# A change to a kernel

A Trainium2 kernel in raw Bass. Each change is traced through the code before it is run; then its result is given, and at the end why.

## The inputs

From the reference program:

~~~python
kernel_name = 'mk_adaln_attn_ffn_d2_seqx_r8_2a09cc'
~~~

The reference program's inputs, by name, type and shape:

~~~text
x: float32 [32, 32, 256]
itok_B_1_198: int32 [32]
itok_B_0_7: int32 [32]
cond_1: float32 [32, 1]
itok_Bx257_0_4111: int32 [32, 257]
itok_B_37_3939: int32 [32]
L0_cond_weights: float32 [200, 32, 32]
L0_attn_ln_g: float32 [256]
L0_attn_ln_b: float32 [256]
L0_attn_Wq: float32 [256, 256]
L0_attn_bq: float32 [256]
L0_attn_Wk: float32 [256, 256]
L0_attn_bk: float32 [256]
L0_attn_Wv: float32 [256, 256]
L0_attn_bv: float32 [256]
L0_attn_Wo: float32 [256, 256]
L0_attn_bo: float32 [256]
L0_cond2_Wg: float32 [256, 1024]
L0_cond2_Wu: float32 [256, 1024]
L0_cond2_Wd: float32 [1024, 256]
L0_cond2_Ag: float32 [8, 256, 16]
L0_cond2_Bg: float32 [8, 16, 1024]
L0_cond2_Au: float32 [8, 256, 16]
L0_cond2_Bu: float32 [8, 16, 1024]
L0_cond2_Ad: float32 [8, 1024, 16]
L0_cond2_Bd: float32 [8, 16, 256]
L0_ffn_w_gate: float32 [1024, 256]
L0_ffn_w_up: float32 [1024, 256]
L0_ffn_w_down: float32 [256, 1024]
L1_cond_Wq: float32 [256, 256]
L1_cond_Wk: float32 [256, 256]
L1_cond_Wv: float32 [256, 256]
L1_cond_Wo: float32 [256, 256]
L1_attn_Wq: float32 [256, 256]
L1_attn_Wk: float32 [256, 256]
L1_attn_Wv: float32 [256, 256]
L1_attn_Wo: float32 [256, 256]
L1_attn_bank_weights: float32 [16, 4]
L1_attn_memories: float32 [4, 16, 16, 16]
L1_attn_memory_norms: float32 [4, 16, 16]
L1_cond2_Wq: float32 [256, 256]
L1_cond2_Wk: float32 [128, 256]
L1_cond2_Wv: float32 [128, 256]
L1_cond2_Wo: float32 [256, 256]
L1_cond2_q_norm_scale: float32 [32]
L1_cond2_k_norm_scale: float32 [32]
L1_cond2_k_blocks: float32 [4112, 4, 16, 32]
L1_cond2_v_blocks: float32 [4112, 4, 16, 32]
L1_ffn_Wr: float32 [16, 256]
L1_ffn_bias: float32 [16]
L1_ffn_Wg: float32 [16, 256, 128]
L1_ffn_Wu: float32 [16, 256, 128]
L1_ffn_Wd: float32 [16, 128, 256]
L1_ffn_sWg: float32 [256, 128]
L1_ffn_sWu: float32 [256, 128]
L1_ffn_sWd: float32 [128, 256]
~~~

## The kernel

This version passes the check below. Parts that the changes do not touch are left out, as marked.

~~~python
import itertools
from contextlib import ExitStack
import numpy as np
import concourse.bass as bass
from concourse import mybir
F32 = mybir.dt.float32
F32R = mybir.dt.float32r
I32 = mybir.dt.int32
U32 = mybir.dt.uint32
ALU = mybir.AluOpType
ACT = mybir.ActivationFunctionType
AXX = mybir.AxisListType.X
P = 128
B, S, D = 32, 32, 256
# ... lines 15 to 23 left out
GRP, PHD = 4, 32
# ... lines 25 to 27 left out
KVROWS = 16 * NSLOT * BLK
NGT = B + B * S // P
# ... lines 30 to 41 left out
def constants():
# ... lines 43 to 49 left out
    c["quad"] = (p[:, None] // 32 == np.arange(4)[None, :]).astype(np.float32)
# ... lines 51 to 64 left out
    c["quad16"] = c["quad"] / np.float32(16)
# ... lines 66 to 80 left out
def rows(v):
    return np.broadcast_to(v.reshape(1, -1), (P, v.size))
def layout(i):
# ... lines 84 to 97 left out
    small["bv"] = rows(i["L0_attn_bv"])
    small["temp"] = np.repeat(i["cond_1"].reshape(B // 4, 4), 32, axis=1).T
    small["qscale"], small["kscale"] = rows(i["L1_cond2_q_norm_scale"]), rows(i["L1_cond2_k_norm_scale"])
    small["rbias"] = rows(i["L1_ffn_bias"])
# ... lines 102 to 106 left out
    at, cols = {}, []
# ... lines 108 to 110 left out
        at[k] = (n, n + v.shape[1])
# ... lines 112 to 114 left out
    ints = [np.repeat(i["itok_B_1_198"].reshape(B // 4, 4), 32, axis=1).T,
            np.repeat(i["itok_B_37_3939"].reshape(B // 4, 4), 32, axis=1).T,
            rows(i["itok_B_0_7"])]
    pad = np.zeros((P, 1 + B + NSLOT), i["itok_B_37_3939"].dtype)
    pad[:B, 0] = i["itok_B_37_3939"]
    pad[:, 1:1 + B] = rows(i["itok_B_37_3939"])
# ... lines 121 to 149 left out
    kv = [i["L1_cond2_" + n].transpose(0, 2, 1, 3).reshape(KVROWS, GRP * PHD) for n in ("k_blocks", "v_blocks")]
    f["cache"] = np.concatenate(kv, axis=1)
# ... lines 152 to 158 left out
def program(nc, small_at, x_tok_d, x_feat_d, mix_table, small_d, ints_d, wA_d, wB_d, wF_d, wG_d, wL_d, wP_d,
# ... lines 160 to 164 left out
    with ExitStack() as ctx:
        sems = {}
        def sem(name):
            if name not in sems:
                sems[name] = ctx.enter_context(nc.semaphore(name))
            return sems[name]
# ... lines 171 to 177 left out
        wmid = sb("wmid", max(wA_d.shape[1] + wB_d.shape[1] + wL_d.shape[1], 6272))
        wmid_at = nc.sbuf_base - 4 * wmid.shape[1]
# ... lines 180 to 185 left out
        ps = ctx.enter_context(nc.psum_tensor("ps", [P, 8, 512], F32))
        def const(name):
            a, b = small_at[name]
            return small[:, a:b]
        def cut(t, at, n):
            return t[:, at:at + n]
        ident = const("ident")
# ... lines 193 to 206 left out
        at = [0]
# ... lines 208 to 241 left out
        blank = cut(wmid, 5504, ROW)
# ... lines 243 to 259 left out
        class Attention:
            def __init__(self, inp, w_at, in_ready, load, biased, out_to):
                self.inp, self.in_ready, self.load, self.biased, self.out_to = inp, in_ready, load, biased, out_to
                w = cut(wmid, w_at, 2048).rearrange("p (m c o) -> p m c o", m=4, c=KC)
# ... lines 264 to 355 left out
            def vector(self, dve):
                s = self.s
                for c in range(KC):
                    self.wait(dve, "k_done", c + 1)
                    for a in range(2):
                        o = kpar[:, c, a, 0:HALF]
                        par = const("parity")[:, a:a + 1]
                        if self.biased:
                            nc.vector.tensor_scalar(o, ps[:, c, :], const("bk")[:, c:c + 1], par,
# ... lines 365 to 370 left out
                def keep_values(i):
                    self.wait(dve, "v_done", i + 1)
                    v = ps[:, 4 + i, :].rearrange("p (g h a d) -> p g h a d", g=2, h=8, a=2)
                    bv = const("bv").rearrange("p (h a d) -> p h a d", h=8, a=2)
# ... lines 375 to 383 left out
                def up_to_exponent(g):
# ... lines 385 to 391 left out
                    nc.vector.scalar_tensor_tensor(o, ps[:, 4 * hf:4 * hf + 4, g4 * P:(g4 + 1) * P], scale,
                                                   const("causal").rearrange("p (b x) -> p b x", b=4),
# ... lines 394 to 407 left out
                def keep_projection(n):
                    for c in range(KC):
# ... lines 410 to 412 left out
                        if self.biased:
                            if c == 0 and n == 0:
                                dve.wait_ge(sem("ld_x_feat"), 16)
                            nc.vector.scalar_tensor_tensor(to, got, const("bo")[:, c:c + 1], to,
# ... lines 417 to 440 left out
            def scalar(self, act):
                s = self.s
                def keep_queries(n, c):
                    self.wait(act, "q_done", 2 * n + c + 1)
                    bias = const("bq")[:, c:c + 1] if self.biased else 0.0
                    nc.scalar.activation(qT[:, c, n * HALF:(n + 1) * HALF], ps[:, (4 if n else 2) + c, :], ACT.Identity,
                                         bias=bias).then_inc(s("q_kept"), 1)
                def keep_keys(c):
                    self.wait(act, "k_done", KC + c + 1)
                    for a in range(2):
                        bias = const("bk_parity")[:, 2 * c + a:2 * c + a + 1] if self.biased else 0.0
                        nc.scalar.activation(kpar[:, c, a, HALF:T], ps[:, 6 + c, :], ACT.Identity, bias=bias,
                                             scale=const("parity")[:, a:a + 1]).then_inc(s("k_kept_late"), 1)
# ... lines 454 to 458 left out
                def place(g):
# ... lines 460 to 462 left out
                    for j in range(3):
                        q = slice(32 * j, 32 * j + 32)
# ... lines 465 to 495 left out
            def gpsimd(self, pool):
                s = self.s
                for g in range(NT + 2):
                    if g >= 3:
                        self.wait(pool, "placed_last", g - 2)
                    if g < NT:
                        sc = scor[:, g % 4, :].rearrange("p (h k) -> p h k", h=NH)
                        self.wait(pool, "max_done", g + 1)
                        nc.gpsimd.tensor_tensor(sc, sc, amax[:, g, :].unsqueeze(2).to_broadcast([P, NH, S]),
                                                ALU.subtract).then_inc(s("shifted"), 1)
                    if 1 <= g <= NT:
                        pr = prob[(g - 1) % 3].rearrange("p (h k) -> p h k", h=NH)
                        self.wait(pool, "rec_done", g)
                        nc.gpsimd.tensor_tensor(pr, pr, arec[:, g - 1, :].unsqueeze(2).to_broadcast([P, NH, S]),
                                                ALU.mult).then_inc(s("normed"), 1)
                    if g >= 2:
                        q = slice(96, 128)
# ... lines 513 to 518 left out
        class Gated:
# ... lines 520 to 556 left out
            def tensor(self, pe):
# ... lines 558 to 590 left out
                def down(i):
# ... lines 592 to 600 left out
                    cols = [(self.acc(n, oc), slice(oc * P, (oc + 1) * P), not self.lora) for oc in range(KC)]
                    if self.lora:
                        cols.append((ps[:, 2, :], slice(D, D + P), True))
# ... lines 604 to 628 left out
            def x_split_vector(self, dve, n):
                s = self.s
                h = slice(n * HALF, (n + 1) * HALF)
# ... lines 632 to 635 left out
            def x_split_scalar(self, act, n):
                h = slice(n * HALF, (n + 1) * HALF)
# ... lines 638 to 652 left out
            def keep_adapters(self, dve, n):
                s = self.s
                self.wait(dve, "down_done", self.nj * (n + 1))
                nc.vector.tensor_tensor(zdown[:, :].rearrange("p (b t) -> p b t", t=S),
                                        ps[:, 2, :].rearrange("p (b t) -> p b t", t=S),
                                        admask[:, 16 * n:16 * n + 16].unsqueeze(2).to_broadcast([P, 16, S]),
                                        ALU.mult).then_inc(s("zd_ready"), 1)
            def vector(self, dve):
                s = self.s
                for n in range(2):
                    if n >= self.early:
                        self.x_split_vector(dve, n)
                    if self.lora:
                        for m in range(2):
                            self.wait(dve, "z_done", 2 * n + m + 1)
                            nc.vector.tensor_tensor(
                                zmid[2 * n + m].rearrange("p (b t) -> p b t", t=S),
                                ps[:, (0, 6)[n] + m, :].rearrange("p (b t) -> p b t", t=S),
                                admask[:, 16 * n:16 * n + 16].unsqueeze(2).to_broadcast([P, 16, S]),
# ... lines 672 to 780 left out
        def tmp(n, rows=B):
            tmp_at[0] += n
            return work[0:rows, tmp_at[0] - n:tmp_at[0]]
# ... lines 784 to 800 left out
        def row(name, n=None):
            c = const(name)[0:B, :]
            return c if n is None else c[:, 0:n]
        def prep_steps(dve):
# ... lines 805 to 821 left out
            yield 8, lambda: tt(eq, ublk.unsqueeze(1).to_broadcast([B, NU, NKEY]),
                             row("unum").unsqueeze(2).to_broadcast([B, NU, NKEY]), ALU.is_equal)
            yield 8, lambda: tt(eq, eq, tw.unsqueeze(2).to_broadcast([B, NU, NKEY]), ALU.mult)
# ... lines 825 to 835 left out
            for k, v in enumerate((wlo, whi, wval)):
                yield 1, lambda k=k, v=v: tt(spread[:, k], v.unsqueeze(1).to_broadcast([B, B, NWR]),
                                          row("seqeq").unsqueeze(2).to_broadcast([B, B, NWR]), ALU.mult)
            yield 1, lambda: tt(last32, krow[:, P:NKEY].unsqueeze(1).to_broadcast([B, 4, S]),
                             row("seqmod").unsqueeze(2).to_broadcast([B, 4, S]), ALU.mult)
# ... lines 841 to 846 left out
            for i in range(0, NGT, WT):
                shape = [P, WT, B * NWR]
                keys = key_row[:, i:i + WT].unsqueeze(2).to_broadcast(shape)
                lo, hi, val = [writer[:, k].unsqueeze(1).to_broadcast(shape) for k in range(3)]
# ... lines 851 to 860 left out
            yield 1, lambda: ts(tokpos, ints[:, NT:2 * NT], const("tok"), None, ALU.add)
            a3, k3 = [x.rearrange("p (g f) -> p g f", g=NT) for x in (ang, angk)]
            yield 1, lambda: tt(a3, tokpos.unsqueeze(2).to_broadcast([P, NT, 16]),
                             const("inv").unsqueeze(1).to_broadcast([P, NT, 16]), ALU.mult)
# ... lines 865 to 876 left out
            bw, own = const("bw_all"), const("bw_own")
# ... lines 878 to 911 left out
        pairs = cut(wmid, 4096 + 1024, NH // 2 * 32).rearrange("p (i e) -> p i e", i=NH // 2)
        lin_wq = cut(wmid, 4096, 512).rearrange("p (c o) -> p c o", c=KC)
        lin_wo = cut(wmid, 4096 + 512, 512).rearrange("p (c o) -> p c o", c=KC)
        nrc = cut(wmid, 4096 + 1024 + NH // 2 * 32, KC * NBANK * NH).rearrange("p (c m) -> p c m", c=KC)
# ... lines 916 to 940 left out
        def lin_tensor(pe):
# ... lines 942 to 949 left out
            def repeat(n, k):
# ... lines 951 to 956 left out
                q = slice(32 * r, 32 * r + 32)
                nc.tensor.matmul(ps[:, REP_BANK[k % 3], :], const("token")[q, :], sig[q, c, n * HALF:(n + 1) * HALF],
                                 start=True, stop=True).then_inc(sem("lin_repeated"), 1)
            def spread(n, x):
# ... lines 961 to 967 left out
                for i in range(2):
                    for q in range(2):
                        rows, r = slice(64 * q + 32 * c, 64 * q + 32 * c + 32), 2 * (x % 2) + i
                        mm = nc.tensor.matmul(ps[:, 2 * (x % 2) + q, i * QT:(i + 1) * QT], const("sel")[rows, r * P:(r + 1) * P],
                                              share[rows, n, :], start=True, stop=True)
# ... lines 973 to 1015 left out
        def lin_coef(dve):
# ... lines 1017 to 1019 left out
            nc.vector.tensor_reduce(cactive, const("norm_all"), AXX, ALU.add).then_inc(sem("lin_coef"), 1)
# ... lines 1021 to 1066 left out
                if u == 1:
                    lin_sigma(dve, 1, 0)
            scaled(4)
            scaled(5)
            lin_sigma(dve, 1, 1)
            scaled(6)
            scaled(7)
            shares(1)
            keep_projection(0)
            for u in range(8, 16):
                scaled(u)
            keep_projection(1)
        def lin_coef_scalar(act):
            nc.scalar.activation(rms[:, 8:12], rms[:, 8:12], ACT.Exp).then_inc(sem("lin_coef_exp"), 1)
            nc.scalar.activation(rms[:, 3:4], rms[:, 3:4], ACT.Exp).then_inc(sem("lin_coef_exp"), 1)
        def lin_first_scalar(act, c):
            act.wait_ge(sem("lin_neg"), c + 1)
            nc.scalar.activation(expo[:, c, :], neg[:, c, :], ACT.Exp).then_inc(sem("lin_exp"), 1)
        def lin_scalar(act):
            def keep_repeat(n, k):
                act.wait_ge(sem("lin_repeated"), 8 * n + k + 1)
                nc.scalar.activation(sig4[:, k, n * HALF:(n + 1) * HALF], ps[:, REP_BANK[k % 3], :], ACT.Copy)\
                    .then_inc(sem("lin_rep"), 1)
            def exponent(c):
                act.wait_ge(sem("lin_q"), 2 + c + 1)
                nc.scalar.activation(neg[:, c, :], ps[:, Q_BANK[1][c], :], ACT.Relu, scale=-1.0).then_inc(sem("lin_neg"), 1)
                act.wait_ge(sem("lin_neg"), 2 + c + 1)
                nc.scalar.activation(expo[:, c, :], neg[:, c, :], ACT.Exp, scale=-1.0).then_inc(sem("lin_exp"), 1)
            def keep_memories(n):
                for c in range(KC):
                    act.wait_ge(sem("lin_mem"), 2 * n + c + 1)
                    nc.scalar.activation(comb[:, c, n * HALF:(n + 1) * HALF], ps[:, MEM_BANK[n][c], :],
                                         ACT.Copy).then_inc(sem("lin_comb"), 1)
            for k in range(4):
                keep_repeat(0, k)
            exponent(0)
            for k in range(4, 8):
                keep_repeat(0, k)
            exponent(1)
            for k in range(3):
                keep_repeat(1, k)
            keep_memories(0)
            for k in range(3, 8):
                keep_repeat(1, k)
            keep_memories(1)
        qmask = cut(work, 0, 8192).rearrange("p (b g h t) -> p b g h t", b=B, g=GRP, h=2)
        newkv = cut(work, 8192, 2048).rearrange("p (g f) -> p g f", g=NT)
        kTs = [cut(work, a, 640).rearrange("p (b j) -> p b j", b=4) for a in (10240, 8192)]
        kv = cut(wbig, 0, NGT * 256).rearrange("p (i f) -> p i f", i=NGT)
        raw_k = cut(wmid, 5120, 1024).rearrange("p (g k f) -> p g k f", g=NT, k=GRP)
        sqr_k = cut(wmid, 1024, 1024).rearrange("p (g k f) -> p g k f", g=NT, k=GRP)
        qtok = cut(wmid, 3072, 2048).rearrange("p (g f) -> p g f", g=NT)
        raw_q = cut(work, 0, 2048).rearrange("p (g k f) -> p g k f", g=NT, k=8)
        sqr_q = cut(work, 2048, 2048).rearrange("p (g k f) -> p g k f", g=NT, k=8)
        turns_q = cut(work, 4096, 2048).rearrange("p (m g k f) -> p m g k f", m=4, g=4, k=8)
        turns_k = cut(work, 6144, 1024).rearrange("p (m g k f) -> p m g k f", m=4, g=4, k=GRP)
        tables = cut(wmid, 0, 1024).rearrange("p (u m g f) -> p u m g f", u=2, m=4, g=NT)
        pT = cut(wmid, 0, 1024).rearrange("p (b a q) -> p b a q", b=4, a=2)
        plast = cut(wmid, 1024, 256).rearrange("p (a b j) -> p a b j", a=2, b=4)
        plastT = cut(wmid, 1280, 512).rearrange("p (r a q) -> p r a q", r=2, a=2)
        vlast = cut(wmid, 1792, 1024).rearrange("p (r b f) -> p r b f", r=2, b=4)
        pex = cut(wmid, 5120, 960).rearrange("p (r a j) -> p r a j", r=3, a=2)
        page_free = MOE_COLS + wP_d.shape[1]
        masks = split_buf("masks", wbig_at, page_free, B // 4 * NKEY).rearrange("p (q j) -> p q j", q=B // 4)
        token_r = split_buf("token_rows", wbig_at, page_free + B // 4 * NKEY, P)
        assert page_free + B // 4 * NKEY + P <= wbig.shape[1]
        pst = small_buf(B * 6).rearrange("p (b x) -> p b x", b=B)
        oT = cut(wmid, 3072, 2048).rearrange("p (h t) -> p h t", h=2)
        cT = cut(work, 0, 2048).rearrange("p (c t) -> p c t", c=KC)
        page_w = cut(wpage, 0, 1024).rearrange("p (c o) -> p c o", c=KC)
        page_wo = cut(wpage, 1024, 512).rearrange("p (c o) -> p c o", c=KC)
        gsc = small_buf(KC * PHD).rearrange("p (a f) -> p a f", a=2)
        KIND = dict(q=(0, 8, raw_q, sqr_q, turns_q), k=(1, GRP, raw_k, sqr_k, turns_k))
        KV_AT, Q_AT = 0, 4
        def half_of(name, n):
            u, heads, raw, sqr, turns = KIND[name]
            g = slice(4 * n, 4 * n + 4)
            ms = rms[:, 0:64] if name == "q" else rms[:, 64:96]
            ms = ms.rearrange("p (g k) -> p g k", g=NT)[:, g, :]
            if name == "q":
                o = qtok[:, g, :].rearrange("p g (k f) -> p g k f", k=8)
            else:
                o = newkv[:, g, 0:P].rearrange("p g (k f) -> p g k f", k=GRP)
            return heads, raw[:, g], sqr[:, g], turns, ms, o, tables[:, u, :, g, :]
        def make_tables(dve):
            nc.vector.tensor_scalar(gsc[:, 0, :], const("qscale"), 1.0, None, ALU.add).then_inc(sem("page_table"), 1)
            nc.vector.tensor_scalar(gsc[:, 1, :], const("kscale"), 1.0, None, ALU.add).then_inc(sem("page_table"), 1)
            dve.wait_ge(sem("page_table"), 2)
            dve.wait_ge(sem("rope_ready"), 2)
            for u in (1, 0):
                for m, (w, at) in enumerate(((cosb, 0), (sinb, 16), (cosb, 16), (sinb, 0))):
                    nc.vector.tensor_tensor(tables[:, u, m], w, gsc[:, u:u + 1, at:at + 16].to_broadcast([P, NT, 16]),
                                            ALU.mult).then_inc(sem("page_table"), 1)
        def make_masks(dve):
            for q in range(B // 4):
                nc.vector.scalar_tensor_tensor(masks[:, q, :], const("jstep"), thr[:, q:q + 1], const("band"),
                                               ALU.subtract, ALU.min).then_inc(sem("page_table"), 1)
        def rotate(dve, name, n):
            heads, raw, sqr, turns, ms, o, tab = half_of(name, n)
            tt, i = nc.vector.tensor_tensor, n + (0 if name == "k" else 2)
            at = 7 * i
            dve.wait_ge(sem("page_raw"), i + 1)
            dve.wait_ge(sem("page_table"), 10 if name == "q" else 6)
            if n:
                dve.wait_ge(sem("page_rope"), at - 1)
            for m, f in enumerate((0, 16, 16, 0)):
                tt(turns[:, m], raw[:, :, :, f:f + 16], tab[:, m].unsqueeze(2).to_broadcast([P, 4, heads, 16]), ALU.mult)\
                    .then_inc(sem("page_rope"), 1)
            dve.wait_ge(sem("page_sqr"), i + 1)
            nc.vector.tensor_reduce(ms, sqr, AXX, ALU.add).then_inc(sem("page_ms"), 1)
            dve.wait_ge(sem("page_ms"), 2 * i + 1)
            nc.vector.tensor_scalar(ms, ms, 1.0 / PHD, 1e-6, ALU.mult, ALU.add).then_inc(sem("page_ms"), 1)
            dve.wait_ge(sem("page_rope"), at + 4)
            tt(o[:, :, :, 0:16], turns[:, 0], turns[:, 1], ALU.subtract).then_inc(sem("page_rope"), 1)
            tt(o[:, :, :, 16:32], turns[:, 2], turns[:, 3], ALU.add).then_inc(sem("page_rope"), 1)
            dve.wait_ge(sem("page_sqrt"), i + 1)
            nc.vector.reciprocal(ms, ms).then_inc(sem("page_rope"), 1)
            dve.wait_ge(sem("page_rope"), at + 7)
            tt(o, o, ms.unsqueeze(3).to_broadcast([P, 4, heads, PHD]), ALU.mult).then_inc(sem("page_rot"), 1)
        def page_tensor(pe):
            pe.wait_ge(sem("ld_wP"), 16)
            for at, cols in ((KV_AT, slice(2 * P, 4 * P)), (Q_AT, slice(0, 2 * P))):
                for g in range(NT):
                    if at == KV_AT and g % 4 == 0:
                        pe.wait_ge(sem("lin_out"), 2 + g // 2)
                    for k in range(KC):
                        mm = nc.tensor.matmul(ps[:, at + g // 2, (g % 2) * D:(g % 2 + 1) * D], xT[:, k, g * P:(g + 1) * P],
                                              page_w[:, k, cols], start=(k == 0), stop=(k == KC - 1))
                    if g % 4 == 3:
                        mm.then_inc(sem("page_proj"), 1)
            for n in range(2):
                pe.wait_ge(sem("page_rot"), n + 3)
                pe.wait_ge(sem("page_v_raw"), 2)
                for hh in range(2):
                    for g in range(4 * n, 4 * n + 4):
                        tr = nc.tensor.transpose(ps[:, 2 * hh + n, (g % 4) * P:(g % 4 + 1) * P],
                                                 qtok[:, g, hh * P:(hh + 1) * P], ident)
                    tr.then_inc(sem("page_qt"), 1)
            pe.wait_ge(sem("page_qm"), 16)
            pe.wait_ge(sem("page_table"), 10 + B // 4)
            pe.wait_ge(sem("page_token"), 1)
            def keys(q4):
                pe.wait_ge(sem(f"overlay{q4 % 4}"), 16 * 5 * (q4 // 4 + 1))
                if q4:
                    pe.wait_ge(sem("page_kT"), 2 * q4)
                for j in range(4):
                    nc.tensor.transpose(ps[:, 0, j * P:(j + 1) * P], kv[:, 4 * q4 + j, 0:P], ident)
                nc.tensor.transpose(ps[:, 1, 0:P], kv[:, B + q4, 0:P], ident).then_inc(sem("page_k"), 1)
            def scores(b):
                pe.wait_ge(sem("page_kT"), 2 * (b // 4) + 2)
                if b >= 2:
                    pe.wait_ge(sem("page_exp"), 2 * b - 2)
                j = slice(32 * (b % 4), 32 * (b % 4) + 32)
                nc.tensor.matmul(ps[:, 2 + b % 2, 0:2 * NKEY].rearrange("p (a j) -> p a j", a=2), token_r[j, :],
                                 masks[j, b // 4, :].unsqueeze(1).to_broadcast([32, 2, NKEY]), start=True, stop=False)
                for a in range(2):
                    mm = nc.tensor.matmul(ps[:, 2 + b % 2, a * NKEY:(a + 1) * NKEY],
                                          qmask[:, b, 2 * a:2 * a + 2, :, :].rearrange("p g h t -> p (g h t)"),
                                          kTs[b // 4 % 2][:, b % 4, :], start=False, stop=(a == 1))
                mm.then_inc(sem("page_scores"), 1)
            def turn(b):
                pe.wait_ge(sem("page_norm"), 2 * (b + 1))
                if b >= 2:
                    pe.wait_ge(sem("page_pT"), b - 1)
                for a in range(2):
                    tr = nc.tensor.transpose(ps[:, 4 + b % 2, a * P:(a + 1) * P], pex[:, b % 3, a, 0:P], ident)
                tr.then_inc(sem("page_turned"), 1)
            def turn_last(q4):
                if q4:
                    pe.wait_ge(sem("page_lT"), q4)
                for a in range(2):
                    tr = nc.tensor.transpose(ps[:, 6, a * P:(a + 1) * P],
                                             plast[:, a, :, :].rearrange("p b j -> p (b j)"), ident)
                tr.then_inc(sem("page_lturned"), 1)
            def values(q4):
                pe.wait_ge(sem("page_lT"), q4 + 1)
                pe.wait_ge(sem("page_pT"), 4 * q4 + 4)
                pe.wait_ge(sem("page_vlast"), q4 + 1)
                if q4:
                    pe.wait_ge(sem("page_o"), q4)
                for j in range(4):
                    for last in (True, False):
                        for g in range(GRP):
                            o = ps[32 * g:32 * g + 32, 7, 64 * j:64 * j + 64]
                            q = slice((g % 2) * 64, (g % 2) * 64 + 64)
                            v = slice(32 * g, 32 * g + 32)
                            if last:
                                nc.tensor.matmul(o, vlast[:, q4 % 2, j, v], plastT[:, q4 % 2, g // 2, q],
                                                 start=True, stop=False)
                            else:
                                mm = nc.tensor.matmul(o, kv[:, 4 * q4 + j, P:2 * P][:, v], pT[:, j, g // 2, q],
                                                      start=False, stop=True)
                mm.then_inc(sem("page_pv"), 1)
            keys(0)
            scores(0)
            for b in range(B + 2):
                if b + 1 < B:
                    scores(b + 1)
                if 1 <= b <= B:
                    turn(b - 1)
                if b % 4 == 1 and b // 4 + 1 < B // 4:
                    keys(b // 4 + 1)
                if b >= 4 and b % 4 == 0:
                    turn_last(b // 4 - 1)
                if b >= 4 and b % 4 == 1:
                    values(b // 4 - 1)
            pe.wait_ge(sem("page_o"), B // 4)
            for n in range(2):
                for c in range(KC):
                    for k in range(KC):
                        mm = nc.tensor.matmul(ps[:, 2 * c + n, :], page_wo[:, k, c * P:(c + 1) * P],
                                              oT[:, k, n * HALF:(n + 1) * HALF], start=(k == 0), stop=(k == KC - 1))
                    mm.then_inc(sem("page_wo"), 1)
        def page_vector(dve):
            tt = nc.vector.tensor_tensor
            for name in ("k", "q"):
                for n in range(2):
                    rotate(dve, name, n)
            for n in range(2):
                dve.wait_ge(sem("page_qt"), 2 * n + 1)
                for g in range(GRP):
                    nc.vector.tensor_scalar(qmask[:, 16 * n:16 * n + 16, g, 0, :],
                                            ps[:, n, :].rearrange("p (b t) -> p b t", t=S),
                                            const("quad16")[:, g:g + 1], None, ALU.mult).then_inc(sem("page_qm"), 1)
            def before(b):
                dve.wait_ge(sem("page_scores"), b + 1)
                nc.vector.tensor_reduce(pst[:, b, 0:2], ps[:, 2 + b % 2, 0:2 * NKEY].rearrange("p (a j) -> p a j", a=2),
                                        AXX, ALU.max, negate=True).then_inc(sem("page_max"), 1)
            def after(b):
                dve.wait_ge(sem("page_exp"), 2 * b + 2)
                nc.vector.reciprocal(pst[:, b, 4:6], pst[:, b, 2:4]).then_inc(sem("page_rec"), 1)
                dve.wait_ge(sem("page_rec"), b + 1)
                r = pst[:, b, 4:6].unsqueeze(2)
                if b % 4 == 0 and b:
                    dve.wait_ge(sem("page_lturned"), b // 4)
                x = pex[:, b % 3]
                tt(plast[:, :, b % 4, :], x[:, :, P:NKEY], r.to_broadcast([P, 2, S]), ALU.mult).then_inc(sem("page_norm"), 1)
                tt(x[:, :, 0:P], x[:, :, 0:P], r.to_broadcast([P, 2, P]), ALU.mult).then_inc(sem("page_norm"), 1)
            def keep(b):
                dve.wait_ge(sem("page_turned"), b + 1)
                if b % 4 == 0 and b:
                    dve.wait_ge(sem("page_pv"), b // 4)
                nc.vector.tensor_copy(pT[:, b % 4], ps[:, 4 + b % 2, 0:2 * P].rearrange("p (a q) -> p a q", a=2))\
                    .then_inc(sem("page_pT"), 1)
            for b in range(B + 2):
                if b < B:
                    before(b)
                if 1 <= b <= B:
                    after(b - 1)
                if b >= 2:
                    keep(b - 2)
            for n in range(2):
# ... lines 1319 to 1321 left out
        def page_scalar(act):
# ... lines 1323 to 1349 left out
            for n in range(2):
                act.wait_ge(sem("page_qt"), 2 * n + 2)
                for g in range(GRP):
                    nc.scalar.activation(qmask[:, 16 * n:16 * n + 16, g, 1, :],
                                         ps[:, 2 + n, :].rearrange("p (b t) -> p b t", t=S), ACT.Copy,
                                         scale=const("quad16")[:, g:g + 1]).then_inc(sem("page_qm"), 1)
            def keep_last(q4):
                act.wait_ge(sem("page_lturned"), q4 + 1)
                if q4 >= 2:
                    act.wait_ge(sem("page_pv"), q4 - 1)
                nc.scalar.activation(plastT[:, q4 % 2], ps[:, 6, 0:2 * P].rearrange("p (a q) -> p a q", a=2),
                                     ACT.Copy).then_inc(sem("page_lT"), 1)
            def keep_output(q4):
                act.wait_ge(sem("page_pv"), q4 + 1)
# ... lines 1364 to 1405 left out
        def after(n, t=work, top=[r0 + 704]):
            top[0] += n
            return cut(t, top[0] - n, n)
        both, place, own = [after(P).rearrange("p (g e) -> p g e", g=NT) for _ in range(3)]
        before = after(P)
        placef = after(2 * NT).rearrange("p (c g) -> p c g", c=2)
        ebase, dbase, n128, tiles, ahead, delta = [after(NE) for _ in range(6)]
# ... lines 1413 to 1416 left out
        homes = [(wmid, 2048 + MOE_W * k) for k in range(5)] + [(wbig, 8000 + MOE_W * k) for k in range(2)]
# ... lines 1418 to 1448 left out
        def route_tensor(pe, i):
# ... lines 1450 to 1454 left out
            for d in range(1, NT):
                nc.tensor.matmul(ps[:, 2, P + d * NE:2 * P], const("ones"), flat[:, 0:P - d * NE], start=False, stop=(d == NT - 1))
            for g in range(NT):
                mm = nc.tensor.matmul(ps[:, 2, 2 * P:2 * P + NE], const("ones"), both[:, g, :], start=(g == 0), stop=(g == NT - 1))
            mm.then_inc(sem("route_rank"), 1)
        def route_vector(dve):
            tt = nc.vector.tensor_tensor
            bc = lambda a: a.unsqueeze(2).to_broadcast([P, NT, NE])
# ... lines 1463 to 1468 left out
            link(tt(logit, ps[:, 2, 0:P].rearrange("p (g e) -> p g e", g=NT),
                    const("rbias").unsqueeze(1).to_broadcast([P, NT, NE]), ALU.add))
# ... lines 1471 to 1486 left out
            e3 = const("e16").unsqueeze(1).to_broadcast([P, NT, NE])
            tt(oh, e3, bc(bidx[:, :, 0]), ALU.is_equal).then_inc(sem("route_step"), 1)
            tt(wgt, e3, bc(bidx[:, :, 1]), ALU.is_equal).then_inc(sem("route_step"), 1)
            nc.vector.tensor_scalar(before, const("jnum")[:, 0:P], const("slot_at"), None, ALU.is_gt)\
# ... lines 1491 to 1494 left out
            e16 = const("e16")
            nc.vector.tensor_scalar(ebase, e16, float(P), None, ALU.mult).then_inc(sem("route_step"), 1)
            nc.vector.tensor_scalar(dbase, e16, -float(P), float(P * (NE - 1)), ALU.mult, ALU.add).then_inc(sem("route_step"), 1)
            tt(pairs_lt, e16.unsqueeze(1).to_broadcast([P, NE, NE]), e16.unsqueeze(2).to_broadcast([P, NE, NE]), ALU.is_lt)\
# ... lines 1499 to 1509 left out
            over_experts = lambda a: a.unsqueeze(1).to_broadcast([P, NT, NE])
# ... lines 1511 to 1515 left out
            link(tt(steps7, n128.unsqueeze(2).to_broadcast([P, NE, 7]), e16[:, 1:8].unsqueeze(1).to_broadcast([P, NE, 7]),
                    ALU.is_gt))
            link(nc.vector.tensor_reduce(tiles, steps7, AXX, ALU.add))
            link(tt(pairs_lt, pairs_lt, tiles.unsqueeze(1).to_broadcast([P, NE, NE]), ALU.mult))
# ... lines 1520 to 1528 left out
        def over_vector(dve):
# ... lines 1530 to 1535 left out
            by_tile = lambda a: a.unsqueeze(1).to_broadcast([P, NOVER, NE])
            number = const("e16")[:, 0:NOVER].unsqueeze(2).to_broadcast([P, NOVER, NE])
# ... lines 1538 to 1541 left out
            link(tt(over_t, over_oh, by_tile(const("e16")), ALU.mult))
            link(nc.vector.tensor_reduce(jw, over_t, AXX, ALU.add))
            link(ts(jw, jw, float(P), const("slot_at"), ALU.mult, ALU.add))
# ... lines 1545 to 1632 left out
        def experts_gpsimd(pool):
            send = nc.gpsimd.indirect_dma_start
            by = lambda rows: bass.IndirectOffsetOnAxis(ap=rows.bitcast(U32), axis=0)
# ... lines 1636 to 1661 left out
                got.append(cut(wbig, base, k * n).rearrange("p (k n) -> p k n", k=k))
                base += k * n
            return got
        ag, au, wguA, wdA, bd = weights(0, (KC, P), (KC, P), (2 * KC + 2, HID), (HID // P, D + P), (1, D))
        wguB, wdB = weights(wF_d.shape[1], (2 * KC, HID), (HID // P, D))
        shared = w_high[:, NE - LOW, :]
        wguE, wdE = [shared[:, a:a + n * w].rearrange("p (k n) -> p k n", k=n) for a, n, w in ((0, 2 * KC, P), (2 * D, 1, D))]
        lora = {"first": [ag, au], "down_second": bd[:, 0, :]}
        state = {}
        def prep_vector(first):
            def run(dve, i):
                if "prep" not in state:
                    state["prep"] = prep_run(dve)
                state["prep"](PREP[first + i])
            return run
        def prep_tensor(pe, i):
            if i != SPREAD_UNIT:
                return
            pe.wait_ge(sem("prep_step"), N_SPREAD)
            nc.tensor.transpose(ps[:, 3, 0:B], krow[:, 0:P], ident[0:B, 0:B])
            nc.tensor.matmul(ps[:, 3, B:NGT], last32.rearrange("p q j -> p (q j)"), row("seqdiv"), start=True, stop=True)
            nc.tensor.matmul(ps[:, 3, 64:64 + 3 * B * NWR], row("ones"), spread.rearrange("p k b s -> p (k b s)"),
                             start=True, stop=True).then_inc(sem("prep_spread"), 1)
        def angles_scalar(act, i):
            if i != 15:
                return
            act.wait_ge(sem("prep_step"), N_PREP)
            nc.scalar.activation(sinb.rearrange("p g f -> p (g f)"), ang[:, :], ACT.Sin).then_inc(sem("rope_ready"), 1)
            nc.scalar.activation(cosb.rearrange("p g f -> p (g f)"), angc[:, :], ACT.Sin).then_inc(sem("rope_ready"), 1)
            lin_coef_scalar(act)
        def gather(dst, table, rows, bound=None):
            return nc.gpsimd.indirect_dma_start(
                dst, None, table, bass.IndirectOffsetOnAxis(ap=rows.bitcast(U32), axis=0),
                **({} if bound is None else {"bounds_check": bound, "oob_is_err": False}))
        def cached_rows(pool, i):
            if i == 0:
                pool.wait_ge(sem("ffn_z_done"), 4)
                pool.wait_ge(sem("prep_step"), N_SPREAD + 3)
            for t in range(i * B // UNITS, (i + 1) * B // UNITS):
                gather(kv[:, t, :], cache, key_rowi[:, t:t + 1]).then_inc(sem("cached"), 16)
        ffn_a = Gated([], xT, wguA, wdA, HID // P, ("att_out", 0), "ld_wF", ("att_pv_done", NT), ("att_pv_done", NT),
                      lora=lora, out_to=yT, extra_tensor=prep_tensor, extra_vector=prep_vector(0))
        ffn_b = Gated([ffn_a], yT, wguB, wdB, HID // P, ("ffn_out", 0), "ld_wG", ("ffn_up_done", 15), ("ffn_down_done", 15),
                      add=True, out_to=xT, extra_vector=prep_vector(UNITS), extra_scalar=angles_scalar, extra_gpsimd=cached_rows)
        ffn_a.following, ffn_b.early = ffn_b, 1
        moe = Gated([ffn_a, ffn_b], cT, wguE, wdE, 1, ("page_out", 0), "ld_wE", ("page_pv", B // 4), ("page_pv", B // 4),
                    add=True, out_to=xT, extra_tensor=route_tensor, before_vector=route_vector, before_scalar=route_scalar,
                    splits=(xs_e, gus_e, dns_e))
        block = ctx.enter_context(nc.Block())
        @block.sync
        def _(sp):
            sp.dma_start(ints[:, :], ints_d).then_inc(sem("ld_ints"), 16)
            sp.dma_start(x_tok.rearrange("p g f -> p (g f)"), x_tok_d).then_inc(sem("ld_x_tok"), 16)
            sp.dma_start(small[:, 0:n_early], small_d[:, 0:n_early]).then_inc(sem("ld_early"), 16)
            for pair in range(NT // 2):
                sp.wait_ge(sem(f"mix_gather{pair}"), 32)
                if pair == 1:
                    sp.dma_start(wmid[:, 0:2048], wA_d).then_inc(sem("ld_wA"), 16)
            sp.dma_start(small[:, n_early:], small_d[:, n_early:]).then_inc(sem("ld_small"), 16)
            sp.dma_start(xT.rearrange("p c t -> p (c t)"), x_feat_d).then_inc(sem("ld_x_feat"), 16)
            n = wF_d.shape[1]
            sp.dma_start(wbig[:, 0:n], wF_d).then_inc(sem("ld_wF"), 16)
            sp.dma_start(wbig[:, n:n + wG_d.shape[1]], wG_d).then_inc(sem("ld_wG"), 16)
            sp.dma_start(wmid[:, 2048:4096], wB_d).then_inc(sem("ld_late"), 16)
            sp.dma_start(wmid[:, 4096:4096 + wL_d.shape[1]], wL_d).then_inc(sem("ld_late"), 16)
            sp.dma_start(wrt[:, :], wR_d).then_inc(sem("ld_late"), 16)
            sp.wait_ge(sem("att_out"), ATT_TOTAL["out"])
            sp.dma_start(sorted_d.rearrange("(t p) f -> p t f", p=P),
                         blank.unsqueeze(1).to_broadcast([P, N_TILE, ROW])).then_inc(sem("sorted_blank"), 16)
            sp.wait_ge(sem("ffn_out"), 8)
            sp.dma_start(wpage, wP_d).then_inc(sem("ld_wP"), 16)
            sp.wait_ge(sem("lin_scaled"), 16)
            sp.wait_ge(sem("lin_mem"), 4)
            by_expert = wE_d.rearrange("(e p) f -> p e f", p=P)
            sp.dma_start(w_high, by_expert[:, LOW:NE + 1, :]).then_inc(sem("ld_wE"), 16)
            sp.dma_start(w_low, by_expert[:, 0:LOW, :]).then_inc(sem("ld_wE_low"), 16)
            for n in range(2):
                sp.wait_ge(sem("page_rot"), n + 1)
                sp.wait_ge(sem("page_v_raw"), n + 1)
                sp.dma_start(new_kv[n * HALF:(n + 1) * HALF, :].rearrange("(g p) f -> p g f", p=P),
                             newkv[:, 4 * n:4 * n + 4, :]).then_inc(sem("page_new"), 16)
            sp.wait_ge(sem("sent"), 16 * 2 * NT)
            sp.wait_ge(sem("ffn_up_done"), moe.count("up_done", 2))
            for n, t in enumerate((slice(0, 4), slice(4, NE), slice(NE, N_TILE))):
                sp.dma_start(x_tile[:, t, :], sorted_d.rearrange("(t p) f -> p t f", p=P)[:, t, :]).then_inc(sem(f"x_read{n}"), 16)
            sp.wait_ge(sem("route_place"), 3)
            sp.wait_ge(sem("ffn_out"), moe.count("out", 4))
            for j in range(NOVER):
                if j >= 3:
                    sp.wait_ge(sem(f"w_over{j % 3}"), 16 * (j // 3))
                row = nc.sync.value_load(over_w[0:1, j:j + 1], min_val=0, max_val=NE * P)
                sp.dma_start(w_over[j], wE_d[bass.ds(row, P), :]).then_inc(sem(f"w_over{j % 3}"), 16)
            sp.wait_ge(sem("y_sent0"), 16 * 16)
            sp.wait_ge(sem("y_sent1"), 16 * 15)
            for q in range(4):
                for c in range(2):
                    sp.dma_start(chosen[:, 2 * q:2 * q + 2, c, :],
                                 chosen_d.rearrange("(c g p) f -> c p g f", c=2, p=P)[c, :, 2 * q:2 * q + 2])\
                        .then_inc(sem(f"chosen{q}"), 16)
            for q in range(4):
                sp.wait_ge(sem("ffn_out"), moe.count("out", 4 + 2 * q + 2))
                sp.dma_start(out.rearrange("(c p) t -> p c t", p=P)[:, :, q * D:(q + 1) * D],
                             xT[:, :, q * D:(q + 1) * D]).then_inc(sem("stored"), 16)
            sp.wait_ge(sem("stored"), 64)
        @block.gpsimd
        def _(pool):
            pool.wait_ge(sem("mix_rows"), 1)
            for g in range(NT):
                gather(mix_w[:, g, :], mix_table, mix_rows[:, g:g + 1]).then_inc(sem(f"mix_gather{g // 2}"), 16)
            att_a.gpsimd(pool)
            ffn_a.gpsimd(pool)
            ffn_b.gpsimd(pool)
            pool.wait_ge(sem("ffn_down_done"), ffn_b.count("down_done", 16))
            nc.gpsimd.memset(vpar.rearrange("p g a h d -> p (g a h d)"), 0.0).then_inc(sem("zeroed"), 1)
            nc.gpsimd.memset(pdiag.rearrange("p r h q -> p (r h q)"), 0.0).then_inc(sem("zeroed"), 1)
            nc.gpsimd.tensor_copy(token_r, const("token")).then_inc(sem("page_token"), 1)
            pool.wait_ge(sem("cached"), 16 * B)
            att_b.gpsimd(pool)
            pool.wait_ge(sem("prep_step"), N_PREP)
            order = [t for q4 in range(B // 4) for t in [B + q4] + list(range(4 * q4, 4 * q4 + 4))]
            pool.wait_ge(sem("page_new"), 32)
            def last_values(q4):
                pool.wait_ge(sem(f"overlay{q4 % 4}"), 16 * 5 * (q4 // 4 + 1))
                if q4 >= 2:
                    pool.wait_ge(sem("page_pv"), q4 - 1)
                nc.gpsimd.tensor_tensor(vlast[:, q4 % 2], kv[:, B + q4, P:2 * P].unsqueeze(1).to_broadcast([P, 4, P]),
                                        const("quad").unsqueeze(2).to_broadcast([P, 4, P]), ALU.mult)\
                    .then_inc(sem("page_vlast"), 1)
            pool.wait_ge(sem("page_rot"), 2)
            for n, t in enumerate(order):
                q4 = n // 5
                if q4 >= 4 and n % 5 == 0:
                    pool.wait_ge(sem(f"overlay{q4 % 4}"), 16 * 5)
                gather(kv[:, t, :], new_kv, new_rowi[:, t:t + 1], T - 1).then_inc(sem(f"overlay{q4 % 4}"), 16)
                if n % 5 == 4 and n >= 10:
                    last_values(n // 5 - 2)
            last_values(B // 4 - 2)
            last_values(B // 4 - 1)
            moe.gpsimd(pool)
            experts_gpsimd(pool)
        @block.scalar
        def _(act):
            act.wait_ge(sem("masks"), 1)
            z = zeros.unsqueeze(1).to_broadcast([P, 8, 512])
            nc.scalar.activation(vpar.rearrange("p g a h d -> p g (a h d)"), z, ACT.Copy).then_inc(sem("zeroed"), 1)
            nc.scalar.activation(pdiag.rearrange("p r h q -> p (r h q)").rearrange("p (k x) -> p k x", k=8), z, ACT.Copy)\
                .then_inc(sem("zeroed"), 1)
            for h in range(2):
                act.wait_ge(sem("mix_var"), h + 1)
                nc.scalar.activation(rstd[:, 4 * h:4 * h + 4], rstd[:, 4 * h:4 * h + 4], ACT.Sqrt)\
                    .then_inc(sem("mix_sqrt"), 1)
            att_a.scalar(act)
            ffn_a.scalar(act)
            ffn_b.scalar(act)
            act.wait_ge(sem("ffn_down_done"), ffn_b.count("down_done", 16))
            att_b.scalar(act)
            lin_scalar(act)
            page_scalar(act)
            moe.scalar(act)
            experts_scalar(act)
        @block.vector
        def _(dve):
            nc.vector.memset(zeros, 0.0).then_inc(sem("masks"), 1)
            dve.wait_ge(sem("ld_ints"), 16)
            nc.vector.scalar_tensor_tensor(mix_rows, ints[:, 0:NT], 32.0, ints[:, ints_d.shape[1] - NT:ints_d.shape[1]],
                                           ALU.mult, ALU.add).then_inc(sem("mix_rows"), 1)
            dve.wait_ge(sem("ld_early"), 16)
            nc.vector.tensor_scalar(admask[:, :], ints[:, 2 * NT:2 * NT + B], const("adapter"), None, ALU.is_equal)\
                .then_inc(sem("masks"), 1)
            nc.vector.memset(blank[:, 0:D + 1], 0.0).then_inc(sem("masks"), 1)
            nc.vector.tensor_copy(blank[:, D + 1:ROW].bitcast(I32), no_token).then_inc(sem("masks"), 1)
            nc.vector.tensor_scalar(temps[:, :], const("temp"), 4.0, 0.25, ALU.min, ALU.mult).then_inc(sem("masks"), 1)
            def mix_moments(pair):
                dve.wait_ge(sem("mixed"), 2 * pair + 2)
                for g in (2 * pair, 2 * pair + 1):
                    nc.vector.bn_stats(stats[:, g, :], ps[:, pair, (g % 2) * D:(g % 2 + 1) * D]).then_inc(sem("mix_moments"), 1)
                for g in (2 * pair, 2 * pair + 1):
                    dve.wait_ge(sem("mix_moments"), 4 * pair + g % 2 + 1)
                    nc.vector.bn_aggr(meanvar[:, g, :], stats[:, g, :]).then_inc(sem("mix_moments"), 1)
            def mix_normalize(h):
                q = slice(4 * h, 4 * h + 4)
                dve.wait_ge(sem("mix_moments"), 8 * h + 8)
                nc.vector.tensor_scalar(rstd[:, q], meanvar[:, q, 1], 1e-5, None, ALU.add).then_inc(sem("mix_var"), 1)
                dve.wait_ge(sem("mix_sqrt"), h + 1)
                nc.vector.reciprocal(rstd[:, q], rstd[:, q]).then_inc(sem("mix_rstd"), 1)
                dve.wait_ge(sem("mix_rstd"), h + 1)
                for g in range(4 * h, 4 * h + 4):
                    nc.vector.tensor_scalar(xn_tok[:, g, :], ps[:, g // 2, (g % 2) * D:(g % 2 + 1) * D],
                                            meanvar[:, g, 0:1], rstd[:, g:g + 1], ALU.subtract, ALU.mult)\
                        .then_inc(sem("mix_norm"), 1)
            def mix_affine(h):
                for c in range(KC):
                    dve.wait_ge(sem("mix_turned"), 2 * h + c + 1)
                    nc.vector.tensor_scalar(xnT[:, c, h * HALF:(h + 1) * HALF], ps[:, 4 + 2 * c + h, :],
                                            const("ln_g")[:, c:c + 1], const("ln_b")[:, c:c + 1], ALU.mult, ALU.add)\
                        .then_inc(sem("mix_out"), 1)
            mix_moments(0)
            mix_moments(1)
            mix_normalize(0)
# ... lines 1861 to 1877 left out
        def _(pe):
            pe.wait_ge(sem("ld_x_tok"), 16)
            def mix(g):
                pe.wait_ge(sem(f"mix_gather{g // 2}"), 32)
                for j in range(4):
                    q = slice(32 * j, 32 * j + 32)
# ... lines 1884 to 1924 left out
~~~

## The check

Each version is built for the chip and then run in the instruction-level simulator with its race detector on. The run must end, and the outputs must be finite and agree with the reference within bounds. A version can fail by a data race, a semaphore race, a deadlock, NaN or inf, wrong values, a read of memory that it has not written, or a refusal by the build. The simulator fills memory that was never written with NaN and refuses most reads of bytes that still belong to an earlier tile.

## Change 1, to the kernel above

~~~diff
--- before.py
+++ after.py
@@ -1124,7 +1124,6 @@
         pT = cut(wmid, 0, 1024).rearrange("p (b a q) -> p b a q", b=4, a=2)
         plast = cut(wmid, 1024, 256).rearrange("p (a b j) -> p a b j", a=2, b=4)
         plastT = cut(wmid, 1280, 512).rearrange("p (r a q) -> p r a q", r=2, a=2)
-        vlast = cut(wmid, 1792, 1024).rearrange("p (r b f) -> p r b f", r=2, b=4)
         pex = cut(wmid, 5120, 960).rearrange("p (r a j) -> p r a j", r=3, a=2)
         page_free = MOE_COLS + wP_d.shape[1]
         masks = split_buf("masks", wbig_at, page_free, B // 4 * NKEY).rearrange("p (q j) -> p q j", q=B // 4)
@@ -1241,21 +1240,21 @@
             def values(q4):
                 pe.wait_ge(sem("page_lT"), q4 + 1)
                 pe.wait_ge(sem("page_pT"), 4 * q4 + 4)
-                pe.wait_ge(sem("page_vlast"), q4 + 1)
                 if q4:
                     pe.wait_ge(sem("page_o"), q4)
                 for j in range(4):
-                    for last in (True, False):
+                    for last in (False, True):
                         for g in range(GRP):
                             o = ps[32 * g:32 * g + 32, 7, 64 * j:64 * j + 64]
                             q = slice((g % 2) * 64, (g % 2) * 64 + 64)
                             v = slice(32 * g, 32 * g + 32)
                             if last:
-                                nc.tensor.matmul(o, vlast[:, q4 % 2, j, v], plastT[:, q4 % 2, g // 2, q],
+                                rows = slice(32 * j, 32 * j + 32)
+                                mm = nc.tensor.matmul(o, kv[rows, B + q4, P + 32 * g:P + 32 * g + 32],
+                                                      plastT[rows, q4 % 2, g // 2, q], start=False, stop=True)
+                            else:
+                                nc.tensor.matmul(o, kv[:, 4 * q4 + j, P:2 * P][:, v], pT[:, j, g // 2, q],
                                                  start=True, stop=False)
-                            else:
-                                mm = nc.tensor.matmul(o, kv[:, 4 * q4 + j, P:2 * P][:, v], pT[:, j, g // 2, q],
-                                                      start=False, stop=True)
                 mm.then_inc(sem("page_pv"), 1)
             keys(0)
             scores(0)
@@ -1780,23 +1779,12 @@
             pool.wait_ge(sem("prep_step"), N_PREP)
             order = [t for q4 in range(B // 4) for t in [B + q4] + list(range(4 * q4, 4 * q4 + 4))]
             pool.wait_ge(sem("page_new"), 32)
-            def last_values(q4):
-                pool.wait_ge(sem(f"overlay{q4 % 4}"), 16 * 5 * (q4 // 4 + 1))
-                if q4 >= 2:
-                    pool.wait_ge(sem("page_pv"), q4 - 1)
-                nc.gpsimd.tensor_tensor(vlast[:, q4 % 2], kv[:, B + q4, P:2 * P].unsqueeze(1).to_broadcast([P, 4, P]),
-                                        const("quad").unsqueeze(2).to_broadcast([P, 4, P]), ALU.mult)\
-                    .then_inc(sem("page_vlast"), 1)
             pool.wait_ge(sem("page_rot"), 2)
             for n, t in enumerate(order):
                 q4 = n // 5
                 if q4 >= 4 and n % 5 == 0:
                     pool.wait_ge(sem(f"overlay{q4 % 4}"), 16 * 5)
                 gather(kv[:, t, :], new_kv, new_rowi[:, t:t + 1], T - 1).then_inc(sem(f"overlay{q4 % 4}"), 16)
-                if n % 5 == 4 and n >= 10:
-                    last_values(n // 5 - 2)
-            last_values(B // 4 - 2)
-            last_values(B // 4 - 1)
             moe.gpsimd(pool)
             experts_gpsimd(pool)
         @block.scalar
~~~

### Trace

1. The diff, hunk by hunk.
   - Hunk 1 deletes the view `vlast`, wmid columns 1792 to 2815.
   - Hunk 2 (`values`) drops the PE wait on `page_vlast` and swaps the order to `(False, True)`. The full product now carries `start=True`. The last-key product becomes K=32, with `kv[rows, B + q4, ...]` against `plastT[rows, ...]` and `start=False`. `mm`, and so the `page_pv` increment, moves to the last-key product. Bank 7 is touched.
   - Hunk 3 deletes `last_values`: its waits on `overlay*` and `page_pv`, its Pool multiply, its `page_vlast` increment and its three call sites.

2. Are leftovers of the deleted names still used? In the printed lines `vlast` occurs only in its view, in `values` and in `last_values`, and `page_vlast` has one wait and one increment. All are removed together, so no printed wait is starved. The left-out lines cannot be checked for the name.

3. Is the new product the same sum? Formerly `vlast[:, r, j, :]` was `kv[:, B+q4, P:2P]` times `quad[:, j]`, which is one on partitions 32j to 32j+31 and zero elsewhere. A K=128 product with it sums exactly those 32 rows. `turn_last` transposes `plast` with its free axis `(b j)`, so partition 32b+key of `plastT` belongs to sequence b of the group.
   - For q4=0, j=0, rows are 0:32.
   - For q4=3, j=2, rows are 64:96 of tile 35.
   - For q4=7, j=3, rows are 96:128 of tile 39.

   The column slice `P + 32 * g` equals `[P:2P][v]`. The values match.

4. Shapes and legality. lhsT is [32, 32], rhs is [32, 64], and the output is 32 partitions by 64 columns, at bank 7 columns 64j to 64j+63. Both operands start at partition 32j, and the output starts at 32g. The tile position is (32j, 32g), among the 0/32/64/96 positions. `scores` already contracts rows 32j, j=3 included. The dtype pair is also one that was multiplied before: `kv` with `pT`, which lies in wmid as `plastT` does.

5. Does the swapped start flag lose a sum? Take j=0.
   - g=0..3 full products with `start=True` each clear the bits of bank 7 in quadrant g, then set columns 0:64.
   - The four K=32 products find those bits set and add.
   - At j=1 the starts clear the bits of each quadrant again, but columns 0:64 are finished and keep their data. Columns 64:128 are overwritten and then added to.
   - At j=3, columns 192:256 go the same way.

   No clear falls between a group's two matmuls, because each g clears only its own quadrant. The PSUM page of the Trainium skill gives the zero region as bank times quadrants written, and this sequence respects it.

6. Who writes `kv[:, B+q4]`, and does PE know it has landed? The Pool gathers raise `overlay{q4 % 4}`, five per group, with tile B+q4 first. The deleted PE wait no longer supplies this order. However, `keys(q4)` on the same engine runs
   `pe.wait_ge(sem(f"overlay{q4 % 4}"), 16 * 5 * (q4 // 4 + 1))`.
   `keys(0)` waits for 80 before the loop. `keys(1)` runs at b=1 and `values(0)` at b=5. `keys(7)` runs at b=25 waiting for 160, and `values(7)` at b=33. Each read follows its full count.

7. Can overlay counts from two groups mix now that Pool is less paced? Before q4=4 Pool waits for `overlay0` at 80, which is every increment of group 0, and only then issues the gathers that raise it to 160. The same holds for q4=5, 6 and 7 on semaphores 1, 2 and 3. A wait for 80 is met only by the first five gathers. The deleted waits in `last_values` are not needed for this.

8. Is `plastT` ready, and when is it rewritten? `values` still waits `page_lT` for q4+1. `keep_last(q4)` for q4≥2 waits `page_pv` for q4-1, the increment of `values(q4-2)`, the last user of slot q4%2. For q4=2 that is 1, and for q4=7 it is 6. The increment sits on the K=32 product with j=3, g=3, now the last one issued. Matmuls complete in program order by the tensor engine page, so the count covers every read of `plastT`, `pT` and `kv`.

9. Does bank 7 collide with its reader? PE waits `page_o` for q4 before a new group. The body of `keep_output` is partly left out, but its visible wait is `page_pv` q4+1. Both are unchanged.

10. Do row tiles collide? The PSUM page warns that two TensorE writes from different row tiles of one tiling mode into one bank and quadrant raise an error. The issue order in quadrant g is (0,32g) with K=128, (0,32g) with K=32, then K=128 for j=1, then (32,32g) with K=32. Row tiles 32j and 32(j+1) are never adjacent. Between them stands a K=128 product in the same quadrant, and its cells include both row tiles, so it shares array rows and columns with each.
    - The pair K=128 g=3 then K=32 g=0 uses disjoint cells, but in quadrants 3 and 0, which the measured rule permits.
    - `scores` mixes K=32 and K=128 into one bank as well, but with all columns, so it does not cover this form completely.

    The Trainium skill does not say how a K=128 matmul orders two row tiles around it. A strict pairwise detector could object here.

11. What did Pool lose? `last_values(7)` made Pool wait for `page_pv` 6 before `moe.gpsimd` and `experts_gpsimd`. Now Pool enters them after issuing the last gather. Their bodies are left out. `moe` is built with `("page_pv", B // 4)`, and routing follows the page output, so the printed structure points to later gates. Are the 40 gathers too deep a burst? Twenty issue before the first overlay wait, against 32 in `cached_rows` without such waits.

12. Is a kv tile overwritten early? `homes` places buffers at wbig 8000, over tiles 31 and up. The printed `w_over` loads wait for `moe.count("out", 4)`, after the page output. Other writers may be in left-out lines.

13. Weighing. The operand rows, accumulate bits, overlay counts and slot reuse all close. The riskiest new access is the K=32 write to bank 7 from changing row tiles. The K=128 product between every two of them is the line that closes it, with some doubt left about a pairwise row-tile check. That would be the first fault met if any is. A pass is the likelier forecast.

Verdict before the run: it passes the check (chance of passing: 66 in 100).

### Result

The version failed with a data race.

~~~text
PsumBankConflict: PSUM bank conflict (core 0): PE WRITE(ps) and the earlier PE WRITE(ps) both use PSUM bank 7, partitions 0-31, and nothing orders them: the earlier instruction is PE instruction #1820 and engine PE is only synchronized with PE instructions through #1805. PSUM collision: two Tensor Engine matmuls from different row tiles (stationary operands at SBUF partitions 0 and 32, tiling mode 32x32) write the same PSUM bank quadrant (partitions 0-31 and 0-31) without ordering. The PE array runs different row tiles of one tiling mode concurrently; on trn2 this is NRT error 1004 (PSUM_COLLISION) at 4 or more fp32 columns per matmul and silently wrong sums at 1-2 columns.
Prior Instruction I-5808 :  PE Matmult out=[dt.float32@ps_set+3584:[[4096, 32], [1, 64]]] in=[dt.float32@wmid_set+1280:[[6272, 32], [1, 64]], dt.float32@wbig_set+8320:[[16128, 32], [1, 32]]] start_tensor_calc=False stop_tensor_calc=True tile_size=(32, 32) tile_position=(0, 0) 
Current Instruction I-5816 :  PE Matmult out=[dt.float32@ps_set+3648:[[4096, 32], [1, 64]]] in=[dt.float32@wmid_set+201984:[[6272, 32], [1, 64]], dt.float32@wbig_set+524416:[[16128, 32], [1, 32]]] start_tensor_calc=False stop_tensor_calc=True tile_size=(32, 32) tile_position=(32, 0) 
~~~

## Trying a fix

The message names two K=32 products: the earlier one at tile position (0, 0), the current one at (32, 0), both on bank 7, partitions 0-31. Offsets 3584 and 3648 are columns 0 and 64, so these are j=0 and j=1 for g=0, eight matmuls apart. PE is synchronized only through #1805, before #1820. The new `rows` slice made the row tile follow j. Step 10 saw the pair but trusted the K=128 product between them, which supplies no completion wait. A repair must make PE wait for one j's last-key products before the next j's. Issuing all full products first would let later `start=True` matmuls clear bits still needed. Between groups `page_o` likely gives the order, and `scores` has `page_exp`.

~~~diff
--- before.py
+++ after.py
@@ -1245,4 +1245,6 @@
                 for j in range(4):
                     for last in (False, True):
+                        if last and j:
+                            pe.wait_ge(sem("page_row_tile"), 3 * q4 + j)
                         for g in range(GRP):
                             o = ps[32 * g:32 * g + 32, 7, 64 * j:64 * j + 64]
@@ -1256,4 +1258,6 @@
                                 nc.tensor.matmul(o, kv[:, 4 * q4 + j, P:2 * P][:, v], pT[:, j, g // 2, q],
                                                  start=True, stop=False)
+                    if j < 3:
+                        mm.then_inc(sem("page_row_tile"), 1)
                 mm.then_inc(sem("page_pv"), 1)
             keys(0)
~~~

The g=3 last-key product of j=0, 1 and 2 raises `page_row_tile`, three per group, so the wait for 3 * q4 + j is met exactly by the previous j, and matmuls complete in program order. The j=3 product keeps its single `page_pv` increment. Its order before the next group rests on `page_o`, partly left out. The other risk is a fault hidden until now, such as Pool entering `moe.gpsimd` earlier. A pass is likely. Chance of passing: 85 in 100.

The patched version passed the check.

The pass confirms that a wait between the last-key products of successive j is enough for the check. Step 9's order through `page_o`, still partly in left-out lines, raised no complaint; the patched version was not run on a chip. The patch removes the reported fault by making the last-key products of one j complete before those of the next are issued. "A repair must make PE wait" is too strong: the kernel before the change passed without that wait, since both its products contract 128 rows.

## Why change 1 failed

The rule that decides the case is in the message and in the PSUM page of the Trainium skill: two TensorE writes from different row tiles of one tiling mode into one bank and quadrant need an order that software supplies. Disjoint columns do not help. Before the change, `vlast[:, q4 % 2, j, v]` contracted all 128 partitions, so no row tile varied within `values`.

Each of these writes has 64 fp32 columns, above the 4 at which the page measured error 1004. But four 128-row products lie between the pair, one of them in the same quadrant. The failing version was not run on a chip, so whether the two writes would meet there is not shown.

The trace in hindsight. Step 10 reached the right pair and dismissed it: "Between them stands a K=128 product in the same quadrant, and its cells include both row tiles". It took an interposed product of another tiling mode for synchronization. Step 13 then called that product "the line that closes it". The rule asks software for synchronization, so the missing `wait_ge` should have led the forecast.

The comparison with `scores` was also weak. Its row tiles do return to the same bank, but there PE waits for `page_exp` at 2b-2, which orders b after b-2 if each exponential follows its scores; the lines that raise `page_exp` are left out. The failing version had nothing similar between successive j inside `values`. The patched version adds that kind of wait with `page_row_tile`. Step 5's accumulate-bit reasoning holds on recount; it addresses another hazard.

To carry over. When a 128-row product becomes products of fewer rows at varying start partitions, list every pair from different row tiles of one tiling mode that writes the same PSUM bank and quadrant, and find a wait that orders them. Disjoint columns or an interposed full-height matmul do not satisfy the check.
